# A change to a kernel

A Trainium2 kernel in raw Bass for eight cores. Each change is traced through the code before it is run; then its result is given, and at the end why.

## The inputs

From the reference program:

~~~python
kernel_name = 'mk_flamingo_gated_d4_seqx_r8_6dfb48'
~~~

The reference program's inputs, by name, type and shape, before any split over the cores:

~~~text
x: float32 [4, 512, 128]
ctx_1024: float32 [4, 77, 128]
mask_Bx1xSxS2_if1: int32 [4, 1, 512, 77]
mask_BxS2_bk0: bool [4, 77]
g_xattn: float32 [4]
g_ffn: float32 [4]
L0_xattn_qkv_w: float32 [384, 128]
L0_xattn_qkv_b: float32 [384]
L0_xattn_sa_out_w: float32 [128, 128]
L0_xattn_sa_out_b: float32 [128]
L0_xattn_in_proj_w: float32 [384, 128]
L0_xattn_in_proj_b: float32 [384]
L0_xattn_mha_out_w: float32 [128, 128]
L0_xattn_mha_out_b: float32 [128]
L0_xattn_lin1_w: float32 [512, 128]
L0_xattn_lin1_b: float32 [512]
L0_xattn_lin2_w: float32 [128, 512]
L0_xattn_lin2_b: float32 [128]
L0_xattn_ln1_g: float32 [128]
L0_xattn_ln1_b: float32 [128]
L0_xattn_ln2_g: float32 [128]
L0_xattn_ln2_b: float32 [128]
L0_xattn_ln3_g: float32 [128]
L0_xattn_ln3_b: float32 [128]
L0_ffn_gate_w: float32 [16, 128]
L0_ffn_gate_b: float32 [16]
L0_ffn_We1: float32 [16, 128, 64]
L0_ffn_be1: float32 [16, 64]
L0_ffn_We2: float32 [16, 64, 128]
L0_ffn_be2: float32 [16, 128]
L0_ffn_We3: float32 [16, 128, 64]
L0_ffn_be3: float32 [16, 64]
L0_ffn_ws1: float32 [128, 128]
L0_ffn_bs1: float32 [128]
L0_ffn_ws2: float32 [128, 128]
L0_ffn_bs2: float32 [128]
L0_ffn_ws3: float32 [128, 128]
L0_ffn_bs3: float32 [128]
L1_xattn_Wv: float32 [8, 8]
L1_xattn_Wk: float32 [8, 8]
L1_xattn_Wq: float32 [8, 8]
L1_xattn_Wo: float32 [128, 128]
L1_xattn_bo: float32 [128]
L1_ffn_gate_w: float32 [8, 128]
L1_ffn_gate_b: float32 [8]
L1_ffn_W1: float32 [8, 128, 512]
L1_ffn_b1: float32 [8, 512]
L1_ffn_W2: float32 [8, 512, 128]
L1_ffn_b2: float32 [8, 128]
L2_xattn_ln_x_w: float32 [128]
L2_xattn_ln_x_b: float32 [128]
L2_xattn_ln_l_w: float32 [128]
L2_xattn_ln_l_b: float32 [128]
L2_xattn_Wq: float32 [128, 512]
L2_xattn_Wkv: float32 [128, 1024]
L2_xattn_q_scale: float32 [64]
L2_xattn_k_scale: float32 [64]
L2_xattn_Wo: float32 [512, 128]
L2_xattn_ln_o_w: float32 [128]
L2_xattn_ln_o_b: float32 [128]
L2_ffn_gate_w: float32 [8, 128]
L2_ffn_expert_bias: float32 [8]
L2_ffn_w1: float32 [8, 128, 352]
L2_ffn_w2: float32 [8, 352, 128]
L2_ffn_w3: float32 [8, 128, 352]
L3_xattn_Wq1: float32 [128, 128]
L3_xattn_Wk1: float32 [128, 128]
L3_xattn_Wv1: float32 [128, 128]
L3_xattn_Wq2: float32 [128, 128]
L3_xattn_Wk2: float32 [128, 128]
L3_xattn_Wv2: float32 [128, 128]
L3_xattn_fc1_w: float32 [128, 128]
L3_xattn_fc1_b: float32 [128]
L3_xattn_fc2_w: float32 [128, 128]
L3_xattn_fc2_b: float32 [128]
L3_xattn_ln1_g: float32 [128]
L3_xattn_ln1_b: float32 [128]
L3_xattn_ln2_g: float32 [128]
L3_xattn_ln2_b: float32 [128]
L3_xattn_ln3_g: float32 [128]
L3_xattn_ln3_b: float32 [128]
L3_ffn_W_fc: float32 [512, 128]
L3_ffn_b_fc: float32 [512]
L3_ffn_A_fc: float32 [16, 128]
L3_ffn_B_fc: float32 [512, 16]
L3_ffn_W_proj: float32 [128, 512]
L3_ffn_b_proj: float32 [128]
L3_ffn_A_proj: float32 [16, 512]
L3_ffn_B_proj: float32 [128, 16]
~~~

## The kernel

This version passes the check below. Parts that the changes do not touch are left out, as marked.

~~~python
from contextlib import ExitStack
import concourse.bass as bass
from concourse import mybir
F32 = mybir.dt.float32
I32 = mybir.dt.int32
U8 = mybir.dt.uint8
U16 = mybir.dt.uint16
BF16 = mybir.dt.bfloat16
ALU = mybir.AluOpType
ACT = mybir.ActivationFunctionType
AX = mybir.AxisListType
P = 128
B, T, S2 = 4, 512, 77
NT = T // P
HALF = T // 2
CORES = 8
J = 2
OWN, OTHER = 0, 1
PAIR, ALONE = (OWN, OTHER), (OWN,)
# ... lines 20 to 26 stand in the diff
          + [f"l2_q{c}" for c in range(4)] + [f"l2_k{c}" for c in range(4)] + [f"l2_v{c}" for c in range(4)]
          + [f"l2_o{c}" for c in range(4)]
# ... lines 29 to 39 left out
PAIR_NORMS = ["l0_in", "l0_1", "l0_2", "l0_3", "l0_moe", "l1_in", "l1_moe"]
OWN_NORMS = ["l2_lat", "l2_out", "l2_moe", "l3_in", "l3_1"]
# ... lines 42 to 49 left out
class Order:
    def __init__(self, *pair, own=()):
        self.pair, self.own = list(pair), list(own)
    def __call__(self, name, j=J - 1):
# ... lines 54 to 59 stand in the diff
    def tag(self, ins):
        ins.then_inc(self.s, 1)
        self.n += 1
    def settle(self):
        if self.n:
            self.eng.wait_ge(self.s, self.n)
    def link(self, ins):
        self.tag(ins)
        self.settle()
def flamingo_kernel(nc, x, ctx_t, ctx_k, attn_mask, key_mask, earlier, half, gates, blocks, cols, rows, consts, picks, own_values,
                    gate16, be2, l1_gate, l2_gate, We1, We2, We3, W1, W2, w1, w2, w3, A_fc, B_fc, A_proj, B_proj, out):
    with ExitStack() as ctx:
# ... lines 72 to 76 left out
        def sem(name):
            if name not in semaphores:
                semaphores[name] = ctx.enter_context(nc.semaphore(name))
            return semaphores[name]
        psum = ctx.enter_context(nc.psum_tensor("psum", [P, 8, 512], F32))
        def bank(j, k):
            return psum[:, 4 * j + k, :]
# ... lines 84 to 91 left out
        be2_sb = sb("be2_sb", [3 * 16, P])
        we1_sb = sb("we1_sb", [P, 16, 64])
        we3_sb = sb("we3_sb", [P, 16, 64])
        we2_sb = sb("we2_sb", [P, 8, P])
# ... lines 96 to 106 left out
        gated_bias = sb("gated_bias", [P, 2])
        lora_sb = sb("lora_sb", [16, 2, 512 + P])
        def blk(name):
            return blocks_sb[:, BLOCKS.index(name), :]
        def col(name):
            i = COLS.index(name)
            return cols_sb[:, i:i + 1]
# ... lines 114 to 121 left out
        def pair_pick(p):
            return picks_sb[0:48, P + 8 + p * P:P + 8 + (p + 1) * P].bitcast(BF16)
        XT = [sb(f"XT{j}", [P, T]) for j in range(J)]
        FA = [sb(f"FA{j}", [P, T]) for j in range(J)]
        FB = [sb(f"FB{j}", [P, T]) for j in range(J)]
        FC = [sb(f"FC{j}", [P, T]) for j in range(J)]
# ... lines 128 to 135 left out
        used = [0]
        def take(n, rows_=P):
            a = arena[0:rows_, used[0]:used[0] + n]
            used[0] += n
            assert used[0] <= 15104, used[0]
            return a
# ... lines 142 to 147 left out
        loaded_l0_moe = sem("loaded_l0_moe")
# ... lines 149 to 159 left out
        ROUNDS = [(0, 1), (B - 1, B - 2)]
# ... lines 161 to 181 left out
            nc.vector.tensor_copy(blk("l1_q"), psum[:, 1, 0:P]).then_inc(folded, 1)
# ... lines 183 to 195 left out
        def stages_of(r):
            LAST = r == len(ROUNDS) - 1
            def rsem(name):
                return sem(f"{name}_{r}")
# ... lines 200 to 227 left out
            def pe_keep_warm(dst, n):
                for _ in range(n):
                    nc.tensor.matmul(dst, picks_sb[:, 0:P].bitcast(BF16), picks_sb[:, 0:T].bitcast(BF16),
                                     start=True, stop=True)
# ... lines 232 to 261 left out
            def dve_norm_scale(dve, name, j):
                dve.wait_ge(norm_rstd, norm(name, j))
                for t in range(norm_tiles(name)):
                    nc.vector.tensor_scalar(XN[j][:, t, :], norm_bank(name, j, 3)[:, t * P:(t + 1) * P],
                                            mv[j][:, t, 0:1], rstd[j][:, t:t + 1],
                                            ALU.subtract, ALU.mult).then_inc(norm_xn, 1)
            def dve_norm(dve, ch, name):
                for j in lanes_of(name):
                    dve_norm_stats(dve, ch, name, j)
                for j in lanes_of(name):
                    dve_norm_scale(dve, name, j)
            def pool_norm(pool, name, lanes=None):
                n = norm_tiles(name)
                for j in lanes or lanes_of(name):
                    pool.wait_ge(norm_var, norm(name, j))
                    nc.gpsimd.tensor_tensor(rstd[j][:, 0:n], var[j][:, 0:n], minus_half[:, 0:n], ALU.pow)\
                        .then_inc(norm_rstd, 1)
            def act_norm(act, name, buf, g=None, b=None, lanes=None):
                for j in lanes or lanes_of(name):
                    act.wait_ge(norm_out, norm(name, j))
                    dst = buf[j][:, :] if name in PAIR_NORMS else buf[OWN][:, tokens(j)]
# ... lines 283 to 295 left out
            att_scores = rsem("att_scores")
            att_centred = rsem("att_centred")
            att_exps = rsem("att_exps")
            att_inv = rsem("att_inv")
            att_normed = rsem("att_normed")
# ... lines 301 to 306 stand in the diff
            FLAT = HU * S2
            CHUNKS = -(-FLAT // P)
            GROUP = 32
            UNITS_OF = {"l0": 2, "l1": 4}
            HEAD_DIM = {"l0": 16, "l1": 8}
            att_units = {"l0": [(j, t, 0) for j in range(J) for t in range(NT)],
                         "l1": [(j, 2 * tp + s, h) for j in range(J) for tp in range(NT // 2) for h in range(2)
                                for s in range(2)]}
            att_base = {"l0": 0, "l1": len(att_units["l0"])}
            used[0] = 0
            RING = 4
            weights = [take(CHUNKS * P) for _ in range(RING)]
            weights_t = [take(CHUNKS * 2 * P).rearrange("p (c q) -> p c q", q=2 * P) for _ in range(4)]
            k_feat = [take(S2) for _ in range(J)]
            row_max = [take(HU) for _ in range(RING)]
            row_sum = [take(HU) for _ in range(RING)]
            row_inv = [take(HU) for _ in range(RING)]
            ATT_END = used[0]
# ... lines 325 to 332 stand in the diff
                return psum[:, 4 * j:4 * j + 2, :].rearrange("p b n -> p (b n)")[:, 4 * P - P:4 * P + 4 * P]
            def pe_keys_values(j, keys, values):
                nc.tensor.matmul(bank(j, 0)[:, 0:S2], keys, ctxT[j][:, :], start=True, stop=True)
                for c in range(CHUNKS):
                    last = nc.tensor.matmul(flat_values(j)[:, c * P:(c + 1) * P], ctx_flat[j][:, c * P:(c + 1) * P],
                                            values, start=True, stop=True)
                return last
            def dve_own_values(j, layer):
                own = own_values_sb[:, ("l0", "l1").index(layer), :].bitcast(BF16)
                return nc.vector.tensor_tensor(v_flat[j].rearrange("p c f -> p (c f)"), flat_values(j), own, ALU.mult)
            def group_parts(layer, group):
                wide = GROUP // HEAD_DIM[layer] * S2
                half, g = (0, group) if layer == "l0" else divmod(group, 2)
                return half, range(g * wide // P, ((g + 1) * wide - 1) // P + 1)
            def score_banks(u):
# ... lines 348 to 358 stand in the diff
                    u = base + n
                    if layer == "l0" and n == len(units) // J:
                        pe.wait_ge(l0_act, l0_a("q", 1))
                    if n >= 2:
                        pe.wait_ge(att_centred, u - 1)
                    for q in range(2):
                        h = half * HU + 4 * q
                        dst = psum[:, 2 * (u % 2) + q, 0:4 * S2]
                        if layer == "l1":
                            nc.tensor.matmul(dst, picks_sb[:, 0:P].bitcast(BF16),
                                             blocked[j][:, t * S2:(t + 1) * S2].unsqueeze(1).to_broadcast([P, 4, S2]),
                                             start=True, stop=False)
# ... lines 371 to 399 stand in the diff
                for n in range(len(units)):
# ... lines 401 to 411 stand in the diff
                    u = base + n
                    act.wait_ge(att_centred, u + 1)
                    w = weights[u % RING][:, 0:FLAT]
# ... lines 415 to 420 left out
                for n in range(len(units)):
# ... lines 422 to 435 stand in the diff
                    u = base + n
                    w, m = weights[u % RING][:, 0:FLAT], row_max[u % RING]
                    s = score_banks(u)
                    dve.wait_ge(att_scores, u + 1)
                    if n >= RING:
                        dve.wait_ge(att_turned, u - RING + 1)
                    ch.link(nc.vector.tensor_reduce(m.rearrange("p (b h) -> p b h", b=2), s, AX.X, ALU.max))
# ... lines 443 to 448 stand in the diff
                    u = base + n
                    if n + 2 < len(units):
                        centre(n + 2)
# ... lines 452 to 466 stand in the diff
                        .then_inc(att_normed, 1)
                    if u - att_base[layer] in meanwhile:
                        meanwhile[u - att_base[layer]]()
            def att_halves(layer):
                return att_base[layer] + len(att_units[layer])
# ... lines 472 to 478 stand in the diff
            l0_d = Order("r1", "kv", "r2", "r3")
            used[0] = 0
            hidden = [take(4 * T) for _ in range(J)]
            def l0_attn_pe(pe):
# ... lines 483 to 507 left out
                pe.wait_ge(l0_act, l0_a("q", 0))
                pe.wait_ge(l0_dve, l0_d("kv", 0))
                att_pe(pe, "l0", FB, lambda: pe.wait_ge(l0_dve, l0_d("kv", 1)))
                for j in range(J):
                    pe.wait_ge(l0_act, l0_a("ca", j))
                    nc.tensor.matmul(bank(j, 2), blk("l0_mo"), FC[j][:, :], start=True, stop=True).then_inc(l0_prod, 1)
                for j in range(J):
                    pe.wait_ge(l0_dve, l0_d("r2", j))
# ... lines 516 to 537 stand in the diff
                    act.wait_ge(l0_prod, l0_p("kv", j))
                    nc.scalar.activation(k_feat[j], bank(j, 0)[:, 0:S2], ACT.Identity, bias=col("l0_bk"))\
                        .then_inc(l0_act, 1)
                act_norm(act, "l0_1", FA, "ln1_g", "ln1_b")
                for j in range(J):
                    act.wait_ge(l0_prod, l0_p("q", j))
                    nc.scalar.activation(FB[j][:, :], bank(j, 3), ACT.Identity, bias=col("l0_bq")).then_inc(l0_act, 1)
# ... lines 545 to 549 left out
                for j in range(J):
                    act.wait_ge(l0_prod, l0_p("up", j))
                    for c in range(4):
                        last = nc.scalar.activation(hidden[j][:, c * T:(c + 1) * T], bank(j, c), ACT.Relu,
                                                    bias=col(f"l0_bup{c}"))
                    last.then_inc(l0_act, 1)
                act_norm(act, "l0_3", FA, "ln3_g", "ln3_b")
            def l0_attn_dve(dve, ch):
# ... lines 558 to 583 left out
                for j in range(J):
                    dve.wait_ge(l0_prod, l0_p("mo", j))
# ... lines 586 to 600 stand in the diff
                for j in range(J):
                    nc.gpsimd.memset(ctx_flat[j][:, FLAT:], 0.0)
                    nc.gpsimd.tensor_copy(by_head(ctx_flat[j][:, 0:FLAT]),
                                          ctxT[j][:, :].unsqueeze(1).to_broadcast([P, HU, S2])).then_inc(ctx_flat_made, 1)
# ... lines 605 to 608 left out
            route_e = rsem("route_e")
            route_x = rsem("route_x")
            route = Order("l0", own=("l1", "l2"))
# ... lines 612 to 626 left out
            def route_exp(act, name, n, js=PAIR):
                act.wait_ge(route_e, route(name, js[-1]))
                l = every(js, both_logit)[:, :, 0:n]
                nc.scalar.activation(l, l, ACT.Exp).then_inc(route_x, len(js))
# ... lines 631 to 672 left out
            def turned(dst, n):
                return dst.bitcast(BF16)[0:3 * n, 0:T]
            def pe_turn_combine(pe, dst, j, n):
                for t in range(NT):
                    i = (j * NT + t) * 3 * n
                    last = nc.tensor.transpose(turned(dst, n)[:, t * P:(t + 1) * P], both_parts[:, i:i + 3 * n],
# ... lines 679 to 783 stand in the diff
                sc, s16 = both_score[:, :, :], both_score[:, :, :].rearrange("p t (g i) -> p (t g) i", i=4)
# ... lines 785 to 798 left out
                ch.link(nc.vector.tensor_scalar(group_a, group_a, 1.0, -LOW, ALU.subtract, ALU.mult))
# ... lines 800 to 829 stand in the diff
            l1_a = Order("k", "ca")
            l1_dve = rsem("l1_dve")
            l1_keys = rsem("l1_keys")
            def l1_head_keys(eng, j):
                return eng.tensor_tensor(k_heads[j].rearrange("p (h s) -> p h s", s=S2),
                                         k_feat[j].unsqueeze(1).to_broadcast([P, 16, S2]),
                                         const("heads8").unsqueeze(2).to_broadcast([P, 16, S2]), ALU.mult)
            def l1_out_bank(j):
                return psum[:, 4, :] if LAST and j == OTHER else bank(j, 2) if not LAST else psum[:, 6, :]
            def l1_out_pe(pe, j):
                pe.wait_ge(l1_act, l1_a("ca", j))
                nc.tensor.matmul(l1_out_bank(j), blk("l1_o"), FC[j][:, :], start=True, stop=True).then_inc(l1_prod, 1)
            def l1_heads_act(act, j):
                act.wait_ge(att_pv, att_base["l1"] + len(att_units["l1"]) // J * (j + 1))
                nc.scalar.activation(FC[j][:, :], psum[:, 6 + j, :], ACT.Copy).then_inc(l1_act, 1)
            def l1_add_dve(dve, j):
                dve.wait_ge(l1_prod, l1_p("o", j))
# ... lines 847 to 869 stand in the diff
                def own_norm_in():
# ... lines 871 to 883 stand in the diff
                    act_norm(act, "l1_moe", FA, lanes=(OWN,))
# ... lines 885 to 911 stand in the diff
            E8 = 8
            EARLY = 7
            l1m_prod = rsem("l1m_prod")
            l1m_p = Order("gate", own=("count", "turn"))
            l1m_route = rsem("l1m_route")
# ... lines 917 to 930 left out
            before = sb("before", [P, 2, NT + 1, E8])
# ... lines 932 to 1227 left out
                def values(kc, bank_):
                    lhs = FB[j][:, key_cols(kc)] if kc < 4 else kv_ctx[:, :]
                    nc.tensor.matmul(psum[0:key_rows(kc), bank_, :], lhs, blk4("l2_v0"),
                                     start=True, stop=True).then_inc(l2_v, 1)
# ... lines 1232 to 1550 left out
                def back(n):
                    e, c = n // HC, n % HC
                    m = hid_rows(c)
                    pe.wait_ge(l2m_hid, n + 1)
                    nc.tensor.matmul(psum[:, 6, :], l2w2_sb[0:m, e, c, :], m2_hid[n % 2][0:m, :],
                                     start=(e == 0 and c == 0), stop=(e == E8 - 1 and c == HC - 1)).then_inc(l2m_back, 1)
# ... lines 1557 to 1945 left out
        L0_MOE_LOADS = [
            (gate16_sb[:, :], gate16)] + [
            (be2_sb[k * 16:(k + 1) * 16, :], be2) for k in range(3)] + [
            (we1_sb[:, :, :], We1.rearrange("e d i -> d e i")), (we3_sb[:, :, :], We3.rearrange("e d i -> d e i")),
            (we2_sb[:, :, :], We2.rearrange("(p two) i d -> (two i) p d", two=2))]
# ... lines 1951 to 1963 left out
        SP, PE, ACTIVATION, DVE, POOL = range(5)
# ... lines 1965 to 2089 left out
    for core in range(CORES):
# ... lines 2091 to 2106 left out
~~~

## The check

Each version is built for the chip and then run in the instruction-level simulator with its race detector on. The run must end, and the outputs must be finite and agree with the reference within bounds. A version can fail by a data race, a semaphore race, a deadlock, NaN or inf, wrong values, a read of memory that it has not written, or a refusal by the build. The simulator fills memory that was never written with NaN and refuses most reads of bytes that still belong to an earlier tile. The race detector takes semaphore waits and drains, with what follows from them, as order. Queue order serves between TensorE's matmuls and transposes, except in the row-tile case below; on another engine it does not order a compute instruction's write after an earlier compute instruction's read, whatever the distance. It also counts as data races, when nothing orders them, two engines on one PSUM bank and 32-partition quadrant, reads included; two matmuls from different row tiles of one tiling mode into one bank and quadrant; and two Pool instructions in which different Q7 cores both read or both write the same 16 partitions, the cores being counted from each operand's start partition. A wait on an engine's compute instruction covers its earlier compute instructions. Most reads of SBUF or PSUM bytes last written under another tensor's name are refused, padding included.

## Change 1, to the kernel above

~~~diff
--- before.py
+++ after.py
@@ -20,7 +20,7 @@
 EPS = 1e-5
 LOW = -1e30
 CAP = 320
-PAIR_WARM, OWN_WARM, HALF_WARM = 13, 8, 5
+PAIR_WARM, OWN_WARM, HALF_WARM, L0_WARM, FFN_WARM = 13, 8, 5, (4, 6, 4), (4, 2)
 BLOCKS = (["l0_v", "l0_sa", "l0_q", "l0_k", "l0_mv", "l0_mo"] + [f"l0_up{c}" for c in range(4)]
           + [f"l0_down{c}" for c in range(4)] + ["l0_s1", "l0_s3", "l0_s2"]
           + ["l1_q", "l1_k", "l1_v", "l1_o"]
@@ -54,6 +54,11 @@
         if name in self.pair:
             return self.pair.index(name) * J + j + 1
         return len(self.pair) * J + self.own.index(name) + 1
+class Steps:
+    def __init__(self, *steps):
+        self.steps = list(steps)
+    def __call__(self, name, j=0):
+        return self.steps.index((name, j)) + 1
 class Chain:
     def __init__(self, eng, s):
         self.eng, self.s, self.n = eng, s, 0
@@ -301,6 +306,8 @@
             att_turned = rsem("att_turned")
             att_moved = rsem("att_moved")
             att_pv = rsem("att_pv")
+            att_last_normed = sem("att_last_normed")
+            att_last_moved = sem("att_last_moved")
             ctx_flat_made = rsem("ctx_flat_made")
             att_padded = rsem("att_padded")
             HU = 8
@@ -325,8 +332,9 @@
             KEPT = 15104 - J * (2 * HU * S2 + 2 * CHUNKS * P)
             used[0] = max(ATT_END, KEPT)
             k_heads = [take(2 * HU * S2) for _ in range(J)]
+            v_flat = [take(CHUNKS * P).rearrange("p (c f) -> p c f", f=P) for _ in range(J)]
             ctx_flat = [take(CHUNKS * P) for _ in range(J)]
-            v_flat = [take(CHUNKS * P).rearrange("p (c f) -> p c f", f=P) for _ in range(J)]
+            CTX_AT = used[0] - J * CHUNKS * P
             mask_in = [FC[j][:, 0:NT * S2].bitcast(I32) for j in range(J)]
             blocked = [sb(f"blocked{j}", [P, NT * S2], BF16)[:, :] for j in range(J)]
             def flat_values(j):
@@ -348,11 +356,18 @@
                 return psum[:, 2 * (u % 2):2 * (u % 2) + 2, 0:4 * S2].rearrange("p b (h s) -> p b h s", s=S2)
             def by_bank(w):
                 return w.rearrange("p (b h s) -> p b h s", b=2, s=S2)
-            def turned_chunks():
-                return psum[:, 4:6, :].rearrange("p b n -> p (b n)")[:, 0:CHUNKS * P]
+            def turned_chunks(layer, n):
+                first = 2 * ((att_base[layer] + n + 1) % 2) if n == len(att_units[layer]) - 2 else 4
+                return psum[:, first:first + 2, :].rearrange("p b n -> p (b n)")[:, 0:CHUNKS * P]
+            def att_done(layer, n):
+                return att_base[layer] - (layer == "l1") + n + 1
+            def tile_ends(layer):
+                if layer == "l0":
+                    return {n: n % NT for n in range(J * NT)}
+                return {n: att_units["l1"][n][1] for n in range(len(att_units["l1"])) if att_units["l1"][n][2] == 1}
             def by_head(w):
                 return w.rearrange("p (h s) -> p h s", s=S2)
-            def att_pe(pe, layer, Q, second_batch, meanwhile={}):
+            def att_pe(pe, layer, Q, second_batch, meanwhile={}, begins=None):
                 units, base, ub = att_units[layer], att_base[layer], UNITS_OF[layer]
                 def scores(n):
                     j, t, half = units[n]
@@ -371,29 +386,44 @@
                         last = nc.tensor.matmul(dst, Q[j][:, t * P:(t + 1) * P], k_heads[j][:, h * S2:(h + 4) * S2],
                                                 start=(layer == "l0"), stop=True)
                     last.then_inc(att_scores, 1)
+                ends, last_unit = tile_ends(layer), len(units) - 1
                 def turn(n):
                     u = base + n
-                    pe.wait_ge(att_normed, u + 1)
-                    if n >= 1:
-                        pe.wait_ge(att_moved, u)
+                    if n == last_unit:
+                        pe.wait_ge(att_last_normed, 2 * r + 1 + (layer == "l1"))
+                        pe.wait_ge(att_moved, att_done(layer, n - 2))
+                    else:
+                        pe.wait_ge(att_normed, att_done(layer, n))
+                        if 1 <= n < last_unit - 1:
+                            pe.wait_ge(att_moved, att_done(layer, n - 1))
                     for c in range(CHUNKS):
-                        last = nc.tensor.transpose(turned_chunks()[:, c * P:(c + 1) * P],
+                        last = nc.tensor.transpose(turned_chunks(layer, n)[:, c * P:(c + 1) * P],
                                                    weights[u % RING][:, c * P:(c + 1) * P], ident)
                     last.then_inc(att_turned, 1)
-                def outputs_of(b):
-                    j, t, _ = units[ub * b]
-                    pe.wait_ge(att_moved, base + ub * (b + 1))
+                def outputs_of(n):
+                    j, t = units[n][0], ends[n]
+                    b = n // ub
+                    if n >= last_unit - 1:
+                        pe.wait_ge(att_last_moved, 2 * r + 1 + (layer == "l1"))
+                    if n == last_unit:
+                        pe.wait_ge(att_moved, att_done(layer, n - 1))
+                    elif n == last_unit - 1:
+                        pe.wait_ge(att_moved, att_done(layer, n - 1))
+                    else:
+                        pe.wait_ge(att_moved, att_done(layer, n))
                     parts_of = [group_parts(layer, g) for g in range(P // GROUP)]
                     for i in range(max(len(chunks) for _, chunks in parts_of)):
                         for g, (half, chunks) in enumerate(parts_of):
                             if i < len(chunks):
                                 rows_ = slice(g * GROUP, (g + 1) * GROUP)
                                 w = weights_t[(b * ub // 2 + half) % 4]
-                                last = nc.tensor.matmul(psum[rows_, 6 + j, t * P:(t + 2) * P],
-                                                        v_flat[j][:, chunks[i], rows_], w[:, chunks[i], :],
+                                last = nc.tensor.matmul(psum[rows_, 6 + j, t * P:(t + 1) * P],
+                                                        v_flat[j][:, chunks[i], rows_], w[:, chunks[i], t % 2 * P:(t % 2 + 1) * P],
                                                         start=(i == 0), stop=(i == len(chunks) - 1))
-                    last.then_inc(att_pv, ub)
+                    last.then_inc(att_pv, ub // 2)
                 for n in range(RING):
+                    if n == 2 and begins:
+                        begins()
                     scores(n)
                 second_batch()
                 pe.wait_ge(att_padded, 1 if layer == "l0" else 2)
@@ -401,11 +431,16 @@
                     if n + RING < len(units):
                         scores(n + RING)
                     turn(n)
-                    if n >= ub and n % ub == 0:
-                        outputs_of(n // ub - 1)
+                    if n - 1 in ends:
+                        outputs_of(n - 1)
                     if n in meanwhile:
                         meanwhile[n]()
-                outputs_of(len(units) // ub - 1)
+                outputs_of(last_unit)
+            def turned_home(n):
+                return weights_t[n // 2 % 4][:, :, n % 2 * P:(n % 2 + 1) * P]
+            def tile_outputs(layer, n):
+                ub = UNITS_OF[layer]
+                return att_base[layer] + ub * (n // ub) + ub // 2 * (n % 2 + 1)
             def att_act(act, layer, scale, second_norm=None, meanwhile={}):
                 units, base = att_units[layer], att_base[layer]
                 def exps(n):
@@ -422,14 +457,16 @@
                     u, g, s = base + n, n // 2, n % 2
                     if n + RING - 1 < len(units):
                         exps(n + RING - 1)
+                    if n == len(units) - 2:
+                        continue
                     act.wait_ge(att_turned, u + 1)
                     if g >= 4:
-                        act.wait_ge(att_pv, base + 2 * (g - 4) + 2)
-                    nc.scalar.activation(weights_t[g % 4][:, :, s * P:(s + 1) * P],
-                                         turned_chunks().rearrange("p (c q) -> p c q", q=P), ACT.Copy).then_inc(att_moved, 1)
+                        act.wait_ge(att_pv, tile_outputs(layer, n - 8))
+                    nc.scalar.activation(turned_home(n), turned_chunks(layer, n).rearrange("p (c q) -> p c q", q=P), ACT.Copy)\
+                        .then_inc(att_moved, 1)
                     if n in meanwhile:
                         meanwhile[n]()
-            def att_dve(dve, ch, layer, second_batch, meanwhile={}):
+            def att_dve(dve, ch, layer, second_batch, meanwhile={}, begins=None):
                 units, base = att_units[layer], att_base[layer]
                 def centre(n):
                     j, t, half = units[n]
@@ -443,6 +480,8 @@
                     nc.vector.tensor_tensor(by_bank(w), s, m.rearrange("p (b h) -> p b h", b=2).unsqueeze(3)
                                             .to_broadcast([P, 2, 4, S2]), ALU.subtract).then_inc(att_centred, 1)
                 centre(0)
+                if begins:
+                    begins()
                 centre(1)
                 second_batch()
                 for n in range(len(units)):
@@ -452,15 +491,26 @@
                     dve.wait_ge(att_exps, u + 1)
                     ch.link(nc.vector.tensor_reduce(row_sum[u % RING], by_head(weights[u % RING][:, 0:FLAT]), AX.X, ALU.add))
                     if n >= RING:
-                        dve.wait_ge(att_normed, u - RING + 1)
+                        dve.wait_ge(att_normed, att_done(layer, n - RING))
                     nc.vector.reciprocal(row_inv[u % RING], row_sum[u % RING]).then_inc(att_inv, 1)
                     if n in meanwhile:
                         meanwhile[n]()
+                n = len(units) - 1
+                w = by_head(weights[(base + n) % RING][:, 0:FLAT])
+                ch.settle()
+                dve.wait_ge(att_inv, base + n + 1)
+                nc.vector.tensor_tensor(w, w, row_inv[(base + n) % RING].unsqueeze(2).to_broadcast([P, HU, S2]), ALU.mult)\
+                    .then_inc(att_last_normed, 1)
+                dve.wait_ge(att_turned, base + n)
+                if n - 1 >= 8:
+                    dve.wait_ge(att_pv, tile_outputs(layer, n - 1 - 8))
+                nc.vector.tensor_copy(turned_home(n - 1), turned_chunks(layer, n - 1).rearrange("p (c q) -> p c q", q=P))\
+                    .then_inc(att_last_moved, 1)
             def att_pool(pool, layer, meanwhile={}):
                 for u in range(RING):
                     last = nc.gpsimd.memset(weights[u][:, FLAT:], 0.0)
                 last.then_inc(att_padded, 1)
-                for u in range(att_base[layer], att_base[layer] + len(att_units[layer])):
+                for u in range(att_base[layer], att_base[layer] + len(att_units[layer]) - 1):
                     pool.wait_ge(att_inv, u + 1)
                     w = by_head(weights[u % RING][:, 0:FLAT])
                     nc.gpsimd.tensor_tensor(w, w, row_inv[u % RING].unsqueeze(2).to_broadcast([P, HU, S2]), ALU.mult)\
@@ -472,7 +522,8 @@
             x_new = rsem("x_new")
             x_blk = Order("l0_attn", "l0_moe", "l1_attn", "l1_moe", "l2_attn", "l2_moe", own=("l3_attn", "l3_ffn"))
             l0_prod = rsem("l0_prod")
-            l0_p = Order("sa", "kv", "q", "mo", "up", "down")
+            l0_p = Steps(*[(n, j) for n in ("sa", "kv", "q", "mo") for j in range(J)],
+                         ("up", 0), ("up", 1), ("down", 0), ("down", 1))
             l0_act = rsem("l0_act")
             l0_a = Order("k", "q", "ca", "up")
             l0_dve = rsem("l0_dve")
@@ -516,22 +567,32 @@
                     pe_norm_in(pe, "l0_2", j, FB[j][:, :])
                 for j in range(J):
                     pe_norm_out(pe, "l0_2", j)
-                for j in range(J):
+                def up(j):
                     pe.wait_ge(norm_T, norm("l0_2", j))
                     for c in range(4):
                         last = nc.tensor.matmul(bank(j, c), blk(f"l0_up{c}"), FA[j][:, :], start=True, stop=True)
                     last.then_inc(l0_prod, 1)
-                for j in range(J):
-                    pe.wait_ge(l0_act, l0_a("up", j))
-                    for c in range(4):
+                def down(j, chunks):
+                    if chunks[0] == 0:
+                        pe.wait_ge(l0_act, l0_a("up", j))
+                    for c in chunks:
                         last = nc.tensor.matmul(bank(j, 0), blk(f"l0_down{c}"), hidden[j][:, c * T:(c + 1) * T],
                                                 start=(c == 0), stop=(c == 3))
-                    last.then_inc(l0_prod, 1)
-                for j in range(J):
+                    if chunks[-1] == 3:
+                        last.then_inc(l0_prod, 1)
+                def third_norm(j):
                     pe.wait_ge(l0_dve, l0_d("r3", j))
-                    pe_norm_in(pe, "l0_3", j, FB[j][:, :])
-                for j in range(J):
-                    pe_norm_out(pe, "l0_3", j)
+                    pe_norm_in(pe, "l0_3", j, FB[j][:, :], 0)
+                up(0)
+                up(1)
+                down(0, (0, 1, 2, 3))
+                down(1, (0,))
+                third_norm(0)
+                down(1, (1, 2, 3))
+                pe_keep_warm(bank(1, 2), FFN_WARM[0])
+                pe_norm_out(pe, "l0_3", 0)
+                third_norm(1)
+                pe_keep_warm(bank(1, 2), FFN_WARM[1])
             def l0_attn_act(act):
                 act_norm(act, "l0_in", FA)
                 for j in range(J):
@@ -586,15 +647,26 @@
                     nc.vector.scalar_tensor_tensor(FB[j][:, :], bank(j, 2), col("l0_bmo"), FA[j][:, :],
                                                    ALU.add, ALU.add).then_inc(l0_dve, 1)
                 dve_norm(dve, ch, "l0_2")
-                for j in range(J):
+                def third_sum(j):
                     dve.wait_ge(l0_prod, l0_p("down", j))
                     nc.vector.scalar_tensor_tensor(FB[j][:, :], bank(j, 0), col("l0_bdown"), FA[j][:, :],
                                                    ALU.add, ALU.add).then_inc(l0_dve, 1)
-                dve_norm(dve, ch, "l0_3")
-                for j in range(J):
+                def to_x(j):
                     dve.wait_ge(norm_T, norm("l0_3", j))
                     nc.vector.scalar_tensor_tensor(XT[j][:, :], FA[j][:, :], tg_sb[:, 0:1], XT[j][:, :],
                                                    ALU.mult, ALU.add).then_inc(x_new, 1)
+                third_sum(0)
+                dve_norm_stats(dve, ch, "l0_3", 0)
+                dve_norm_scale(dve, "l0_3", 0)
+                third_sum(1)
+                to_x(0)
+                dve_norm_stats(dve, ch, "l0_3", 1)
+                dve_norm_stats(dve, ch, "l0_moe", 0)
+                dve_norm_scale(dve, "l0_3", 1)
+                dve_norm_scale(dve, "l0_moe", 0)
+                to_x(1)
+                dve_norm_stats(dve, ch, "l0_moe", 1)
+                dve_norm_scale(dve, "l0_moe", 1)
             def l0_attn_pool(pool):
                 pool_norm(pool, "l0_in")
                 pool.wait_ge(ctx_in, 16 * 2 * J * (r + 1))
@@ -679,105 +751,143 @@
                                                picks_sb[:, 0:P].bitcast(BF16))
                 return last
             used[0] = 0
-            combine_t = [take(T, 48).bitcast(BF16)[:, 0:T] for _ in range(J)]
+            combine_t = [take(T // 2, 48).bitcast(BF16) for _ in range(J)]
             combine_f = [take(T, 48) for _ in range(J)]
-            m0_gate = [take(T) for _ in range(J)]
-            m0_mid = [take(T) for _ in range(J)]
-            m0_hid = [take(T) for _ in range(J)]
-            m0_lin = [take(T) for _ in range(J)]
-            L0_EARLY = 6
-            m0_early = [take(T) for _ in range(L0_EARLY)]
+            m0_mid = [None, [take(T) for _ in range(8)]]
             pair_sums = take(4 * JT * 6)
             group_sc = take(4 * JT)
             group_a = take(4 * JT)
             group_b = take(4 * JT)
+            m0_mid[0] = [take(T) for _ in range(8)]
+            m0_gate = [take(T) for _ in range(2)]
+            m0_lin = [take(T) for _ in range(2)]
+            m0_shared = [FC[j][:, :] for j in range(J)]
+            m0_hid = [FB[0][:, :], FB[1][:, :], FC[0][:, :], FC[1][:, :]]
+            assert used[0] <= CTX_AT
             PAIRS = 8
             l0m_prod = rsem("l0m_prod")
-            l0m_p = Order("gate", "turn", "y")
+            l0m_p = Order("gate", "turn")
             l0m_route = rsem("l0m_route")
             l0m_ct = rsem("l0m_ct")
             l0m_early = rsem("l0m_early")
             l0m_pair = rsem("l0m_pair")
             l0m_mid = rsem("l0m_mid")
             l0m_front = rsem("l0m_front")
-            l0m_silu = rsem("l0m_silu")
             l0m_hid = rsem("l0m_hid")
             l0m_back = rsem("l0m_back")
-            l0m_units = [(p, j) for p in range(PAIRS) for j in range(J)]
-            l0m_ahead = l0m_units[:L0_EARLY] + [(PAIRS, j) for j in range(J)]
+            l0m_products = [(p, j) for j in range(J) for p in (PAIRS, *range(PAIRS))]
+            SECOND, THIRD, TURN = 2, 9, 15
+            def product_banks(v):
+                if v < THIRD:
+                    slot = v % 2
+                else:
+                    slot = (THIRD % 2, 1 - THIRD % 2, 2)[(v - THIRD - (v > TURN + 1) * 2) % 3]
+                return (bank(slot, 0), bank(slot, 1)) if slot < 2 else (bank(0, 2), bank(1, 2))
+            def product_waits(v):
+                return v - 1 if v < THIRD + 2 or v > TURN + 1 else v - 2
+            l0m_units = [(p, j) for j in range(J) for p in range(PAIRS)]
+            def spread_bank(u):
+                p, j = l0m_units[u]
+                return bank(j, (2, 0, 1)[p % 3])
             def l0_moe_pe(pe):
-                for j in range(J):
+                def norm_begins(j):
                     pe.wait_ge(x_new, x_blk("l0_attn", j))
-                    pe_norm_in(pe, "l0_moe", j, XT[j][:, :])
-                for j in range(J):
-                    pe_norm_out(pe, "l0_moe", j)
-                pe.wait_ge(loaded_l0_moe, 16 * len(L0_MOE_LOADS))
-                for j in range(J):
+                    pe_norm_in(pe, "l0_moe", j, XT[j][:, :], 0)
+                def gate(j):
                     pe.wait_ge(norm_T, norm("l0_moe", j))
                     pe_logits(pe, bank(j, 2), FA[j], gate16_sb[:, :], 16).then_inc(l0m_prod, 1)
-                def products(p, j):
+                def products(v):
+                    p, j = l0m_products[v]
                     if p < PAIRS:
                         w1_, w3_ = we1_sb[:, 2 * p:2 * p + 2, :], we3_sb[:, 2 * p:2 * p + 2, :]
                     else:
                         w1_, w3_ = blk("l0_s1"), blk("l0_s3")
-                    nc.tensor.matmul(bank(j, 0), w1_, FA[j][:, :], start=True, stop=True)
-                    return nc.tensor.matmul(bank(j, 1), w3_, FA[j][:, :], start=True, stop=True)
-                for v, (p, j) in enumerate(l0m_ahead):
-                    if v == L0_EARLY:
-                        for i in range(J):
-                            pe.wait_ge(l0m_route, i + 1)
-                            pe_turn_combine(pe, bank(i, 2), i, 16).then_inc(l0m_prod, 1)
-                    if v >= J:
-                        pe.wait_ge(l0m_pair, v - J + 1)
-                    products(p, j).then_inc(l0m_early, 1)
-                for j in range(J):
-                    pe.wait_ge(l0m_mid, len(l0m_ahead) - J + j + 1)
-                    nc.tensor.matmul(bank(j, 3), blk("l0_s2"), m0_hid[j], start=True, stop=False).then_inc(l0m_back, 1)
+                    if v >= 2:
+                        pe.wait_ge(l0m_pair, product_waits(v))
+                    if v == THIRD + 2:
+                        pe.wait_ge(route_e, route("l0", J - 1))
+                    gate_bank, lin_bank = product_banks(v)
+                    nc.tensor.matmul(gate_bank, w1_, FA[j][:, :], start=True, stop=True)
+                    nc.tensor.matmul(lin_bank, w3_, FA[j][:, :], start=True, stop=True).then_inc(l0m_early, 1)
+                def shared(j):
+                    pe.wait_ge(l0m_mid, l0m_products.index((PAIRS, j)) + 1)
+                    nc.tensor.matmul(bank(j, 3), blk("l0_s2"), m0_shared[j], start=True, stop=False).then_inc(l0m_back, 1)
                 def front(u):
                     p, j = l0m_units[u]
-                    if u < J:
+                    if p == 0:
                         pe.wait_ge(l0m_ct, j + 1)
+                    elif p < 3:
+                        pe.wait_ge(l0m_pair, len(l0m_products))
                     else:
-                        pe.wait_ge(l0m_hid, u - J + 1)
-                    last = nc.tensor.matmul(bank(j, 2), pair_pick(p), combine_t[j], start=True, stop=True)
-                    if u >= L0_EARLY:
-                        last = products(p, j)
-                    last.then_inc(l0m_front, 1)
+                        pe.wait_ge(l0m_hid, u - 2)
+                    nc.tensor.matmul(spread_bank(u), pair_pick(p), combine_t[j], start=True, stop=True).then_inc(l0m_front, 1)
                 def back(u):
                     p, j = l0m_units[u]
+                    if p == 0:
+                        nc.tensor.matmul(bank(j, 3), be2_sb[:, :], combine_f[j], start=False, stop=False)
                     pe.wait_ge(l0m_hid, u + 1)
-                    nc.tensor.matmul(bank(j, 3), we2_sb[:, p, :], m0_hid[j], start=False, stop=(p == PAIRS - 1))\
+                    nc.tensor.matmul(bank(j, 3), we2_sb[:, p, :], m0_hid[u % 4], start=False, stop=(p == PAIRS - 1))\
                         .then_inc(l0m_back, 1)
+                norm_begins(0)
+                pe_keep_warm(bank(1, 0), L0_WARM[0])
+                pe_norm_out(pe, "l0_3", 1)
+                pe_keep_warm(bank(1, 0), L0_WARM[1])
+                norm_begins(1)
+                pe_norm_out(pe, "l0_moe", 0)
+                pe_keep_warm(bank(1, 0), L0_WARM[2])
+                pe.wait_ge(loaded_l0_moe, 16 * len(L0_MOE_LOADS))
+                gate(0)
+                for v in range(SECOND):
+                    products(v)
+                pe_norm_out(pe, "l0_moe", 1)
+                products(SECOND)
+                gate(1)
+                for v in range(SECOND + 1, len(l0m_products)):
+                    products(v)
+                    if v == 5:
+                        shared(0)
+                    elif v == 14:
+                        shared(1)
+                    elif v == TURN:
+                        pe.wait_ge(l0m_pair, TURN)
+                        for j in range(J):
+                            pe.wait_ge(l0m_route, j + 1)
+                            pe_turn_combine(pe, bank(j, 2), j, 16).then_inc(l0m_prod, 1)
+                for u in range(2):
+                    front(u)
                 for u in range(len(l0m_units)):
-                    front(u)
-                    if u < J:
-                        nc.tensor.matmul(bank(u, 3), be2_sb[:, :], combine_f[u], start=False, stop=False)
-                    if u >= 1:
-                        back(u - 1)
-                pe_keys_values(0, blk("l1_q"), blk("l1_v")).then_inc(l1_prod, 1)
-                back(len(l0m_units) - 1)
+                    if u + 2 < len(l0m_units):
+                        front(u + 2)
+                    back(u)
+                    if u == PAIRS + 1:
+                        pe.wait_ge(x_new, x_blk("l0_moe", 0))
+                        pe_norm_in(pe, "l1_in", 0, XT[0][:, :], 0)
+                    elif u == PAIRS + 2:
+                        pe_keys_values(0, blk("l1_q"), blk("l1_v")).then_inc(l1_prod, 1)
+                pe_norm_out(pe, "l1_in", 0)
             def l0_moe_act(act):
-                act_norm(act, "l0_moe", FA)
-                route_exp(act, "l0", 16)
-                for v, (p, j) in enumerate(l0m_ahead):
-                    if v == L0_EARLY:
+                act_norm(act, "l0_moe", FA, lanes=(0,))
+                for v, (p, j) in enumerate(l0m_products):
+                    if v == SECOND:
+                        act_norm(act, "l0_moe", FA, lanes=(1,))
+                    elif v == SECOND + 2:
+                        route_exp(act, "l0", 16)
+                    elif v == TURN + 1:
                         for i in range(J):
                             act.wait_ge(l0m_prod, l0m_p("turn", i))
-                            nc.scalar.activation(combine_f[i], turned(bank(i, 2), 16), ACT.Copy)
-                            nc.scalar.activation(combine_t[i], turned(bank(i, 2), 16), ACT.Copy).then_inc(l0m_ct, 1)
+                            nc.scalar.activation(combine_t[i], turned(bank(i, 2), 16), ACT.Copy)
+                            nc.scalar.activation(combine_f[i], turned(bank(i, 2), 16), ACT.Copy).then_inc(l0m_ct, 1)
                     act.wait_ge(l0m_early, v + 1)
-                    if v >= J:
-                        act.wait_ge(l0m_mid, v - J + 1)
-                    nc.scalar.activation(m0_gate[j], bank(j, 0), ACT.Silu, bias=col(f"be1_{p}" if p < PAIRS else "bs1"))
-                    nc.scalar.activation(m0_lin[j], bank(j, 1), ACT.Identity,
-                                         bias=col(f"be3_{p}" if p < PAIRS else "bs3")).then_inc(l0m_pair, 1)
-                for u, (p, j) in enumerate(l0m_units):
-                    if u >= L0_EARLY:
-                        act.wait_ge(l0m_front, u + 1)
-                        act.wait_ge(l0m_hid, u - J + 1)
-                        nc.scalar.activation(m0_gate[j], bank(j, 0), ACT.Silu, bias=col(f"be1_{p}")).then_inc(l0m_silu, 1)
+                    if v >= 2:
+                        act.wait_ge(l0m_mid, v - 1)
+                    name = f"_{p}" if p < PAIRS else ""
+                    gate_bank, lin_bank = product_banks(v)
+                    nc.scalar.activation(m0_gate[v % 2], gate_bank, ACT.Silu, bias=col("be1" + name if name else "bs1"))
+                    nc.scalar.activation(m0_lin[v % 2], lin_bank, ACT.Identity,
+                                         bias=col("be3" + name if name else "bs3")).then_inc(l0m_pair, 1)
+                l1_keys_act(act, 0)
+                act_norm(act, "l1_in", FA, lanes=(0,))
             def l0_moe_dve(dve, ch):
-                dve_norm(dve, ch, "l0_moe")
                 dve.wait_ge(l0m_prod, l0m_p("gate", J - 1))
                 route_centre(ch, "l0", lambda j: token_logits(bank(j, 2), 16), 16)
                 route_softmax(dve, ch, "l0", 16)
@@ -800,30 +910,36 @@
                 ch.link(nc.vector.tensor_tensor(s16, s16, group_a.unsqueeze(2).to_broadcast([P, 4 * JT, 4]), ALU.add))
                 choose_two(ch, sc, 16, const("first16"))
                 combine_two(ch, 16).then_inc(l0m_route, J)
-                for u, (p, j) in enumerate(l0m_units):
-                    if u < L0_EARLY:
-                        dve.wait_ge(l0m_mid, u + 1)
-                        mid = m0_early[u]
-                    else:
-                        mid = m0_mid[j]
-                        if p == PAIRS - 2:
-                            ch.tag(nc.vector.tensor_scalar(XT[j][:, :], XT[j][:, :], gated_bias[:, 0:1], None, ALU.add))
-                        dve.wait_ge(l0m_silu, u - L0_EARLY + 1)
-                        ch.link(nc.vector.scalar_tensor_tensor(mid, bank(j, 1), col(f"be3_{p}"), m0_gate[j],
-                                                               ALU.add, ALU.mult))
-                    dve.wait_ge(l0m_front, u + 1)
-                    dve.wait_ge(l0m_back, u + 1)
-                    nc.vector.tensor_tensor(m0_hid[j], bank(j, 2), mid, ALU.mult).then_inc(l0m_hid, 1)
                 for j in range(J):
-                    dve.wait_ge(l0m_back, len(l0m_units) + j + 1)
+                    ch.tag(nc.vector.tensor_scalar(XT[j][:, :], XT[j][:, :], gated_bias[:, 0:1], None, ALU.add))
+                def to_x(j):
+                    dve.wait_ge(l0m_back, J + PAIRS * (j + 1))
                     nc.vector.scalar_tensor_tensor(XT[j][:, :], bank(j, 3), tg_sb[:, 4:5], XT[j][:, :],
                                                    ALU.mult, ALU.add).then_inc(x_new, 1)
+                for u, (p, j) in enumerate(l0m_units):
+                    dve.wait_ge(l0m_mid, l0m_products.index((p, j)) + 1)
+                    dve.wait_ge(l0m_front, u + 1)
+                    if u >= 2:
+                        dve.wait_ge(l0m_back, J if u < 4 else J + u - 3)
+                    nc.vector.tensor_tensor(m0_hid[u % 4], spread_bank(u), m0_mid[j][p], ALU.mult).then_inc(l0m_hid, 1)
+                    if u == PAIRS:
+                        to_x(0)
+                    elif u == PAIRS + 3:
+                        dve_norm_stats(dve, ch, "l1_in", 0)
+                    elif u == PAIRS + 5:
+                        dve_norm_scale(dve, "l1_in", 0)
+                l1_values_dve(dve, 0).then_inc(l1_dve, 1)
+                to_x(1)
             def l0_moe_pool(pool):
                 pool_norm(pool, "l0_moe")
-                for v, (p, j) in enumerate(l0m_ahead):
+                for v, (p, j) in enumerate(l0m_products):
                     pool.wait_ge(l0m_pair, v + 1)
-                    dst = m0_early[v] if p < PAIRS else m0_hid[j]
-                    nc.gpsimd.tensor_tensor(dst, m0_gate[j], m0_lin[j], ALU.mult).then_inc(l0m_mid, 1)
+                    dst = m0_mid[j][p] if p < PAIRS else m0_shared[j]
+                    nc.gpsimd.tensor_tensor(dst, m0_gate[v % 2], m0_lin[v % 2], ALU.mult).then_inc(l0m_mid, 1)
+                pool_norm(pool, "l1_in", (0,))
+                pool.wait_ge(l0m_mid, len(l0m_products))
+                pool.wait_ge(l1_act, l1_a("k", 0))
+                l1_head_keys(nc.gpsimd, 0).then_inc(l1_keys, 1)
             l1_prod = rsem("l1_prod")
             l1_p = Order("kv", "o")
             l1_act = rsem("l1_act")
@@ -847,23 +963,22 @@
                 nc.vector.scalar_tensor_tensor(XT[j][:, :], l1_out_bank(j), tg_sb[:, 1:2], XT[j][:, :],
                                                ALU.mult, ALU.add).then_inc(x_new, 1)
             def l1_attn_pe(pe):
-                for j in range(J):
-                    pe.wait_ge(x_new, x_blk("l0_moe", j))
-                    pe_norm_in(pe, "l1_in", j, XT[j][:, :], warm=12)
-                    if j == 0:
-                        pe_keys_values(1, blk("l1_q"), blk("l1_v")).then_inc(l1_prod, 1)
+                def second_begins():
+                    pe.wait_ge(x_new, x_blk("l0_moe", 1))
+                    pe_norm_in(pe, "l1_in", 1, XT[1][:, :], 0)
+                    pe_keys_values(1, blk("l1_q"), blk("l1_v")).then_inc(l1_prod, 1)
                 def normed(j):
-                    pe_norm_out(pe, "l1_in", j)
-                    if j == 0:
-                        pe_keep_warm(bank(1, 2), 6)
+                    if j == 1:
+                        pe_norm_out(pe, "l1_in", j)
                     pe.wait_ge(norm_T, norm("l1_in", j))
                     pe.wait_ge(l1_dve, j + 1)
+                    pe.wait_ge(l1_keys, j + 1)
                 def second_batch():
                     normed(1)
-                    pe.wait_ge(l1_keys, 1)
+                    pe.wait_ge(l1_keys, 2)
                 normed(0)
                 if not LAST:
-                    att_pe(pe, "l1", FA, second_batch)
+                    att_pe(pe, "l1", FA, second_batch, begins=second_begins)
                     for j in range(J):
                         l1_out_pe(pe, j)
                     return
@@ -871,13 +986,16 @@
                     pe.wait_ge(x_new, x_blk("l1_attn", OWN))
                     pe_norm_in(pe, "l1_moe", OWN, XT[OWN][:, :])
                 att_pe(pe, "l1", FA, second_batch, {10: lambda: l1_out_pe(pe, OWN), 12: own_norm_in,
-                                                    15: lambda: pe_norm_out(pe, "l1_moe", OWN)})
+                                                    15: lambda: pe_norm_out(pe, "l1_moe", OWN)},
+                       second_begins)
+            def l1_keys_act(act, j):
+                act.wait_ge(l1_prod, l1_p("kv", j))
+                nc.scalar.activation(k_feat[j], bank(j, 0)[:, 0:S2], ACT.Copy).then_inc(l1_act, 1)
             def l1_attn_act(act):
-                for j in range(J):
-                    act.wait_ge(l1_prod, l1_p("kv", j))
-                    nc.scalar.activation(k_feat[j], bank(j, 0)[:, 0:S2], ACT.Copy).then_inc(l1_act, 1)
-                act_norm(act, "l1_in", FA, lanes=(0,))
-                att_act(act, "l1", 1.0 / float(P) ** 0.5, lambda: act_norm(act, "l1_in", FA, lanes=(1,)),
+                def second_norm():
+                    l1_keys_act(act, 1)
+                    act_norm(act, "l1_in", FA, lanes=(1,))
+                att_act(act, "l1", 1.0 / float(P) ** 0.5, second_norm,
                         {9: lambda: l1_heads_act(act, OWN)} if LAST else {})
                 if LAST:
                     l1_heads_act(act, OTHER)
@@ -885,27 +1003,32 @@
                 else:
                     for j in range(J):
                         l1_heads_act(act, j)
+            def l1_values_dve(dve, j):
+                dve.wait_ge(l1_act, l1_a("k", j))
+                return dve_own_values(j, "l1")
             def l1_attn_dve(dve, ch):
-                for j in range(J):
-                    dve_norm_stats(dve, ch, "l1_in", j)
-                def values(j):
-                    dve_norm_scale(dve, "l1_in", j)
-                    dve.wait_ge(l1_act, l1_a("k", j))
-                    return dve_own_values(j, "l1")
-                ch.tag(values(0))
-                l1_head_keys(nc.vector, 0).then_inc(l1_dve, 1)
+                def bias(j):
+                    ch.tag(nc.vector.tensor_scalar(XT[j][:, :], XT[j][:, :], gated_bias[:, 1:2], None, ALU.add))
+                def second_begins():
+                    dve_norm_stats(dve, ch, "l1_in", 1)
                 def second_batch():
-                    values(1).then_inc(l1_dve, 1)
-                    for j in range(J):
-                        ch.tag(nc.vector.tensor_scalar(XT[j][:, :], XT[j][:, :], gated_bias[:, 1:2], None, ALU.add))
+                    dve_norm_scale(dve, "l1_in", 1)
+                    l1_values_dve(dve, 1).then_inc(l1_dve, 1)
+                    if LAST:
+                        bias(OWN)
                 att_dve(dve, ch, "l1", second_batch,
                         {11: lambda: l1_add_dve(dve, OWN), 13: lambda: dve_norm_stats(dve, ch, "l1_moe", OWN),
-                         14: lambda: dve_norm_scale(dve, "l1_moe", OWN)} if LAST else {})
+                         14: lambda: dve_norm_scale(dve, "l1_moe", OWN)} if LAST else {}, second_begins)
+                bias(OTHER)
                 if not LAST:
+                    bias(OWN)
+                    ch.settle()
                     for j in range(J):
                         l1_add_dve(dve, j)
+                else:
+                    ch.settle()
             def l1_attn_pool(pool):
-                pool_norm(pool, "l1_in")
+                pool_norm(pool, "l1_in", (1,))
                 pool.wait_ge(l1_act, l1_a("k", 1))
                 l1_head_keys(nc.gpsimd, 1).then_inc(l1_keys, 1)
                 att_pool(pool, "l1", {13: lambda: pool_norm(pool, "l1_moe", (OWN,))} if LAST else {})
~~~

### Trace

1. The diff, in order.
- Warm counts `L0_WARM`, `FFN_WARM`; class `Steps`.
- Shared semaphores `att_last_normed`, `att_last_moved`.
- `v_flat` and `ctx_flat` swap arena places; `CTX_AT` is added.
- `turned_chunks` takes banks 0-3 for the last-but-one unit. Outputs go out per tile, with `att_pv` stepping by `ub // 2`.
- DVE takes the last normalisation and the last-but-one move from Pool and ACT.
- The l0 feed-forward and its norm are interleaved by lane.
- The l0 MoE is rebuilt: all 18 products first, new `m0_*` buffers, rotating banks.
- l1 lane 0 starts inside the l0 MoE; lane 1 starts through `begins`.
- l1 bias adds are moved.

2. Attention counts. l0 has units 0..7. Pool stops at 6, so `att_normed` reaches 7. ACT skips n=6 by `continue`, so `att_moved` reaches 7. `att_done("l0", n)` is n+1; for l1 it is 7+n+1, matching seven earlier increments. In l1, `outputs_of(15)` waits for 22 = 7+15, and `outputs_of(14)` for 21 plus `att_last_moved`. The shared semaphores ask for 1, 2, 3, 4 over two rounds and two layers, with one increment each. The counts are exact.

3. Can `turn(6)` overwrite live scores? `first` is 2*((6+1)%2)=2, so banks 2 and 3, where unit 7's scores sit. `centre(7)` runs in DVE trip 5, before the reciprocal of unit 6. Pool waits for that reciprocal and PE waits for `att_normed` 7, so the read is over. In l1, n=14 gives u=22, again banks 2 and 3, with unit 15 centred in trip 13. `turn(last)` uses banks 4,5 and waits for every ACT move before the skipped one.

4. Cycle at the tail? DVE normalises the last unit, then waits for `att_turned` base+n, which `turn(last-1)` supplies. PE then does `turn(last)` on `att_last_normed`, and `outputs_of(last-1)` on `att_last_moved`. Each leads forward. The later product into bank 2 (`l0_mo`, or `l1_o` when not `LAST`) follows PE's wait on `att_last_moved`, so no DVE read remains there.

5. `weights_t` reuse. Unit n uses slot n//2%4, half n%2. For l1 n=8 rewrites unit 0's half: `tile_outputs("l1",0)` = 8+0+2 = 10, the first tile's output. n=14 asks `tile_outputs(6)` = 8+4+2 = 14, which the output of end 6 reaches. For l0, b=n//2 and t%2=n%2 pick the same half. Each tile's groups begin with `start` in their own quadrant, after the previous tile has finished accumulating.

6. l0 feed-forward. `Steps` numbers up 9,10 and down 11,12, PE's order. Between `down(1,(0,))` and its rest, bank 4 keeps its partial sum; `FFN_WARM` writes bank 6, whose `up` output ACT has read. `L0_WARM` writes bank 4, and `third_norm(1)` has already waited for `r3` lane 1, DVE's read of it. DVE's stats and scales keep norm order l0_3 0,1 then l0_moe 0,1, as Pool does. `norm_begins(0)` comes before `pe_norm_out(pe, "l0_3", 1)`, which needs DVE's scale of l0_3 lane 1, and before PE needs `to_x(1)`, so there is no cycle.

7. Product banks. v=8 slot 0; 9 slot 1; 10 slot 0; 11 slot 2; 12 slot 1; 13 slot 0; 14 slot 2; 15 slot 1; 16 slot 0; 17 slot 1. Waits: v=9 on 8 (needs v=7), v=12 on 10 (v=9), v=15 on 13 (v=12), v=17 on 16 (v=15). Slot 2 is banks 2 and 6, the logits: v=11 waits for `route_e`. The turn waits for pair 15, so v=14 is read. All hold.

8. MoE buffers. `m0_hid[2]` is `m0_shared[0]`: DVE u=2 waits for `l0m_back` 2, both shared products. u=4 waits for 3, which is `back(0)`. u=15 waits for 14, `back(11)`. Fronts with p>=3 wait for hid u-2, the reader of the same bank at u-3; p=1,2 wait for all 18 pairs; p=0 waits for `l0m_ct`, which marks the second ACT copy. `combine_t` of 256 fp32 gives 512 bf16 columns.

9. Does `to_x(0)` read XT before the tagged bias add is complete? There is no `settle` in between. It waits for `l0m_back` 10, and PE reached `back(7)` only on `l0m_hid` 8, incremented by DVE after the bias add. That chain orders it; `to_x(1)` has the same through 18.

10. Arena. `m0_*` runs: combine to 1536, mid[1] to 5632, sums to 5920, mid[0] to 10016, gate to 11040, lin to 12064. k_heads start at 10080, v_flat at 12544, ctx_flat at 13824; the assert holds and ctx_flat survives. Early k_feat[0] (7680) lies in mid[0][3], read by DVE before PE's key products at u=10. Early k_heads[0] lies over gate and lin; Pool first waits `l0m_mid` 18. DVE's later `weights[2]` overlies mid[1]; its own earlier reads are ordered through `l0m_back` 18. The new Pool operands are all SBUF, as the Trainium skill's PSUM page requires.

11. l1 lane 0. PE's norm-in at u=9 needs `to_x(0)`, done by DVE at u=8 on back 10 = 2+8, reached at PE u=7. Key products write banks 0,1, with lane 1 fronts in 4-6. DVE stats at u=11 and scale at u=13 find their producers earlier. The first scores wait for `norm_T`, `l1_dve` 1 and `l1_keys` 1.

12. l1 lane 1. `begins` sits after scores(1) on PE and after centre(0) on DVE, so both queues meet. DVE's `second_batch` waits for `l1_act` 2 from ACT's `second_norm`. If ACT ran `exps(2)` first, it would wait on `centre(2)`, which follows `second_batch`: a cycle. The place of `second_norm` is in lines left out, as are the norm banks; the printed code shows no fault. Banks 4,5 are turned into only after `l1_dve` 2.

13. The bias moves. `bias(OTHER)` follows lane 1's stats, hence PE's read of XT[1]; `settle` follows it. `bias(OWN)` is followed by chained links before `l1_add_dve` at trip 11.

14. Every traced count and bank rotation closes. The riskiest new access is the last-but-one turn into banks 2,3, closed by `pe.wait_ge(att_normed, att_done(layer, n))`. The remaining doubt is the unprinted ACT order in step 12. The forecast is a pass.

Verdict before the run: it passes the check (chance of passing: 77 in 100).

### Result

The version passed the check. It also gave the right result on a Trainium2 chip.

## Why change 1 passed

A near version failed with a data race:

~~~text
PsumBankConflict: PSUM bank conflict (core 0): Activation READ(psum) and the earlier PE WRITE(psum) both use PSUM bank 0, partitions 0-31, and nothing orders them: the earlier instruction is PE instruction #306 and engine Activation is only synchronized with PE instructions through #305.
Prior Instruction I-903 :  PE Matmult wait:S[l0m_pair_0]>=8 out=[dt.float32@psum_set:[[4096, 128], [1, 512]]] in=[dt.float32@FA1_set:[[512, 128], [1, 512]], dt.float32@blocks_sb_set+1792:[[6784, 128], [1, 128]]] start_tensor_calc=True stop_tensor_calc=True tile_size=(128, 128) tile_position=(0, 0) 
[cut]
~~~

From that version to this one:

~~~diff
--- before.py
+++ after.py
@@ -779,8 +779,11 @@
             SECOND, THIRD, TURN = 2, 9, 15
             def product_banks(v):
-                slot = v % 2 if v < THIRD else (v - THIRD) % 3
+                if v < THIRD:
+                    slot = v % 2
+                else:
+                    slot = (THIRD % 2, 1 - THIRD % 2, 2)[(v - THIRD - (v > TURN + 1) * 2) % 3]
                 return (bank(slot, 0), bank(slot, 1)) if slot < 2 else (bank(0, 2), bank(1, 2))
             def product_waits(v):
-                return v - 1 if v < THIRD + 2 else v - 2
+                return v - 1 if v < THIRD + 2 or v > TURN + 1 else v - 2
             l0m_units = [(p, j) for j in range(J) for p in range(PAIRS)]
             def spread_bank(u):
@@ -857,7 +860,8 @@
                         front(u + 2)
                     back(u)
-                    if u == PAIRS + 2:
+                    if u == PAIRS + 1:
                         pe.wait_ge(x_new, x_blk("l0_moe", 0))
                         pe_norm_in(pe, "l1_in", 0, XT[0][:, :], 0)
+                    elif u == PAIRS + 2:
                         pe_keys_values(0, blk("l1_q"), blk("l1_v")).then_inc(l1_prod, 1)
                 pe_norm_out(pe, "l1_in", 0)
@@ -919,5 +923,5 @@
                         dve.wait_ge(l0m_back, J if u < 4 else J + u - 3)
                     nc.vector.tensor_tensor(m0_hid[u % 4], spread_bank(u), m0_mid[j][p], ALU.mult).then_inc(l0m_hid, 1)
-                    if u == PAIRS + 1:
+                    if u == PAIRS:
                         to_x(0)
                     elif u == PAIRS + 3:
@@ -933,7 +937,8 @@
                     dst = m0_mid[j][p] if p < PAIRS else m0_shared[j]
                     nc.gpsimd.tensor_tensor(dst, m0_gate[v % 2], m0_lin[v % 2], ALU.mult).then_inc(l0m_mid, 1)
+                pool_norm(pool, "l1_in", (0,))
+                pool.wait_ge(l0m_mid, len(l0m_products))
                 pool.wait_ge(l1_act, l1_a("k", 0))
                 l1_head_keys(nc.gpsimd, 0).then_inc(l1_keys, 1)
-                pool_norm(pool, "l1_in", (0,))
             l1_prod = rsem("l1_prod")
             l1_p = Order("kv", "o")
~~~

The place most easily broken is the change from two product slots to three at `THIRD` = 9. Product 8 uses slot 0 (banks 0 and 1). `slot = (THIRD % 2, 1 - THIRD % 2, 2)[...]` puts product 9 in slot 1, last used by product 7, and its wait, `l0m_pair` 8, means that ACT has read product 7.

The near version had `(v - THIRD) % 3`, so product 9 went to slot 0. The message names a PE matmul that waits for `l0m_pair_0` >= 8, reads `FA1_set` and `blocks_sb_set+1792` (block 14, `l0_s1`) and uses PSUM bank 0. That is product 9. ACT's read of product 8 is counted only by `l0m_pair` 9, so nothing orders them. The ACT instruction is not printed; product 8's Silu read is the likely one.

The same hunk guards product 17. Its old slot was 2, banks 2 and 6, where the turned weights wait for ACT, behind `l0m_pair` 15 only (not run). Now it takes slot 1 and waits for 16, which covers product 15.

The deciding rule is the check's and the PSUM page's: two engines on one bank and quadrant must be ordered. The slots and counts come from the code.

The trace in hindsight. The forecast was right. Step 7 decided it: its slots 0, 1, 0, 2, 1, 0, 2, 1, 0, 1 for products 8 to 17 and its waits recount exactly, including product 9 on 8 and product 17 on 16. It did not single out the junction at 9 as the riskiest place; step 14 named the turn into banks 2,3 instead, which also holds.

Step 1 is false in "takes banks 0-3": `first` is 2 in both layers (units 6 and 22), so only banks 2 and 3 are taken, as step 3 says.

Step 12 rested on left-out lines for the place of `second_norm` and the norm banks. The result settles that no deadlock or bank conflict arises there.

To carry over. When a rotation of PSUM banks changes its number of slots partway, list for each product around the junction, and around any other use of a slot's banks, who last read that bank, and compare that reader's count with the wait.
